# A change to a kernel

A Trainium2 kernel in raw Bass. Each change is traced through the code before it is run; then its result is given, and at the end why.

## The inputs

From the reference program:

~~~python
kernel_name = 'mk_sandwich_d1_jaxref_r8_36f747'
~~~

The reference program's inputs, by name, type and shape:

~~~text
L0_attn_x: float32 [16, 256, 128]
L0_attn_Wqkv: float32 [384, 128]
L0_attn_bqkv: float32 [384]
L0_attn_Wout: float32 [128, 128]
L0_attn_bout: float32 [128]
L0_attn_Wimp: float32 [1, 128]
L0_attn_bimp: float32 [1]
L0_attn_Walpha: float32 [16, 128]
L0_attn_balpha: float32 [16]
L0_attn_spike_threshold: float32 []
L0_attn_log_k: float32 [16]
L0_attn_qk_scale: float32 []
L0_ffn_Wr: float32 [8, 128]
L0_ffn_W1: float32 [8, 128, 512]
L0_ffn_b1: float32 [8, 512]
L0_ffn_Wo: float32 [512, 128]
L0_ffn_bo: float32 [128]
L0_ffn_gamma: float32 [128]
L0_ffn_beta: float32 [128]
~~~

## The kernel

This version passes the check below. Parts that the changes do not touch are left out, as marked.

~~~python
from contextlib import ExitStack
from math import factorial
import concourse.bass as bass
from concourse import mybir
ALU = mybir.AluOpType
ACT = mybir.ActivationFunctionType
F32 = mybir.dt.float32
F16 = mybir.dt.float16
BF16 = mybir.dt.bfloat16
AX = mybir.AxisListType.X
ds = bass.ds
P = 128
LN_EPS = 1e-5
FFN_EPS = 1e-12
M_MIN = 1.00000095367431640625
HS = 16.0
WS = 64.0
MASKED = -1e30
def sandwich(nc, x, w_all, b_all, wout, bout, thr, log_k, qk_scale, wr, w1, b1, wo, bo, gamma, beta, out):
    N, C = x.shape
    H = log_k.shape[1]
    D = C // H
    NE, _, FI = w1.shape
    NP_ = w_all.shape[1]
    NT = N // P
    TB = 2
    NB = NT // TB
    FC = FI // P
    QI, KI, VI, II, AI = 0, C, 2 * C, 3 * C, 3 * C + 1
    G4 = 4
    NG = NT // G4
    CH = 1024
# ... lines 33 to 38 left out
    YW = H // 2 * (D + 1)
# ... lines 40 to 48 left out
    with ctx:
# ... lines 50 to 53 left out
        def sem(name):
            return ctx.enter_context(nc.semaphore(name))
        xin = sb("xin", [P, NT, C])
        yatt = xin
        big = sb("big", [P, NT * NP_])
        proj = big[:, :].rearrange("p (t n) -> p t n", n=NP_)
        oma = proj[:, :, AI:AI + H]
        acf = sb("acf", [P, NT, H])
        spk = sb("spk", [P, NT])
        gfac = sb("gfac", [P, NT, 2, H])
        tmt = sb("tmt", [P, NT, 2, H])
# ... lines 65 to 75 left out
        rin = sb("rin", [P, TB * H])
# ... lines 77 to 80 left out
        sc1 = sb("sc1", [P, 4])
        st6 = sb("st6", [P, NT, 6])
        mu = sb("mu", [P, NT])
        var = sb("var", [P, NT])
        tmp = sb("tmp", [P, 2, NT])
        nmr = sb("nmr", [P, NT])
# ... lines 87 to 89 left out
        sq = zaf[:, 0:nvec * D].rearrange("p (v d) -> p v d", d=D)
        s7 = zbf[:, 0:nvec]
        nrm = zbf[:, nvec:2 * nvec]
        mk = zbf[:, 2 * nvec:3 * nvec]
        xn = zaf[:, nvec * D:nvec * D + 2 * G4 * C].rearrange("p (u t n) -> p u t n", u=2, t=G4)
        xnt = zbf[:, 3 * nvec:3 * nvec + 2 * G4 * C].rearrange("p (u n) -> p u n", u=2)
        acc = zbf[:, 5 * nvec:6 * nvec]
        sig = zaf[:, nvec * D + 2 * G4 * C:nvec * D + 2 * G4 * C + NT * (H + 1)].rearrange("p (t n) -> p t n", n=H + 1)
        o = nvec * D + 2 * G4 * C + NT * (H + 1)
        wall = zaf[:, o:o + NP_]
        ball = zaf[:, o + NP_:o + 2 * NP_]
# ... lines 101 to 106 stand in the diff
        o += FC * C
        wouts = big[:, o:o + C]
        o += C
        wrs = big[:, o:o + NE]
# ... lines 111 to 123 left out
        w1h = big[:, o:o + NE * FI // 2].bitcast(F16).rearrange("p (e f) -> p e f", e=NE)
        o += NE * FI // 2
        b16 = big[0:LO + NE, o:o + FI // 2].bitcast(F16)
        o += FI // 2
        ht16 = big[:, o:o + 2 * GT].bitcast(F16).rearrange("p (u s n) -> p u s n", u=2, s=2)
# ... lines 129 to 136 stand in the diff
        br = zaf[:, NT * C:2 * NT * C].rearrange("p (t n) -> p t n", n=C)
        hln = zaf[:, 2 * NT * C:3 * NT * C].rearrange("p (t n) -> p t n", n=C)
        ycp = zbf[:, 0:2 * GC].rearrange("p (u n) -> p u n", u=2)
        ytr = zbf[:, 2 * GC:4 * GC].rearrange("p (u n) -> p u n", u=2)
        hs = ycp
# ... lines 142 to 153 left out
        rank = zbf[:, 4 * GC + 256:4 * GC + 256 + NE]
        score = [ps(f"score{n}", [P, CH]) for n in range(2)]
        tra = [ps(f"tra{n}", [P, 512]) for n in range(2)]
        bld = ps("bld", [P, 8 * P], F16)
# ... lines 158 to 164 stand in the diff
        stat_ok = sem("stat_ok")
        root_ok = sem("root_ok")
        rstd_ok = sem("rstd_ok")
        xn_ok = sem("xn_ok")
        xnt_ps = sem("xnt_ps")
        xnt_ok = sem("xnt_ok")
        proj_ps = sem("proj_ps")
        proj_ok = sem("proj_ok")
        dve_a = sem("dve_a")
        act_a = sem("act_a")
        act_p = sem("act_p")
        fac_ok = sem("fac_ok")
# ... lines 177 to 200 left out
        xc_in = sem("xc_in")
        c_tr = sem("c_tr")
        c_ev = sem("c_ev")
        c_pj = sem("c_pj")
        ao_ok = sem("ao_ok")
# ... lines 206 to 208 left out
        h_tr = sem("h_tr")
# ... lines 210 to 224 left out
        hs_ok = sem("hs_ok")
        hln_ok = sem("hln_ok")
        tm_ps = sem("tm_ps")
        stat_c = sem("stat_c")
        root_c = sem("root_c")
        rstd_c = sem("rstd_c")
        nrm_ok = sem("nrm_ok")
        bn_ok = sem("bn_ok")
        dve_b = sem("dve_b")
        x1_ok = sem("x1_ok")
# ... lines 235 to 238 left out
        h16_ok = sem("h16_ok")
        oh_zero = sem("oh_zero")
        ln_step = sem("ln_step")
        stat_g = sem("stat_g")
# ... lines 243 to 248 stand in the diff
        EUC, HYP = 0, 1
# ... lines 250 to 261 stand in the diff
            sp.dma_start(wrs, wr).then_inc(wc_in, 16)
            sp.dma_start(w1s, w1.rearrange("e p f -> p e f")).then_inc(wc_in, 16)
            sp.dma_start(wos, wo.rearrange("(k p) n -> p k n", p=P)).then_inc(wc_in, 16)
            sp.dma_start(b1s[0:NE, :], b1).then_inc(wc_in, 16)
            sp.dma_start(b1s[LO:LO + NE, :], b1).then_inc(wc_in, 16)
            sp.dma_start(bos, bo.broadcast_to([P, C])).then_inc(wc_in, 16)
            sp.dma_start(gams, gamma.broadcast_to([P, C])).then_inc(wc_in, 16)
            sp.dma_start(bets, beta.broadcast_to([P, C])).then_inc(wc_in, 16)
            sp.wait_ge(t_ps, NB * HALVES)
            sp.dma_start(x1, xv).then_inc(xc_in, 16)
            ov = out.rearrange("(t p) n -> p t n", p=P)
            with sp.Fori(0, NG) as n:
                sp.wait_ge(fin_ok, n + 1)
                sp.dma_start(ov[:, ds(n * G4, G4), :], x1[:, ds(n * G4, G4), :]).then_inc(out_ok, 16)
            sp.wait_ge(out_ok, 16 * NG)
        def reuse(eng, signal, count):
            if not (isinstance(count, int) and count <= 0):
                eng.wait_ge(signal, count)
        def groups(eng, group):
            group(0, 0)
            group(1, 1)
            with eng.Fori(1, NG // 2) as i:
                group(i * 2, 0)
                group(i * 2 + 1, 1)
        def expert_groups(eng, group):
            group(0, 0)
            group(1, 1)
            with eng.Fori(1, NG // 2 - 1) as i:
                group(i * 2, 0)
                group(i * 2 + 1, 1)
            group(NG - 2, 0)
            group(NG - 1, 1, last=True)
# ... lines 294 to 308 left out
        def _(pool):
# ... lines 310 to 323 left out
            def tokens(b):
# ... lines 325 to 346 left out
                for t in range(TB):
                    for side in range(2):
                        src = vec[:, t, 2 * side:2 * side + 2, :, :].rearrange("p a h d -> p (a h) d")
                        src = src.unsqueeze(2).broadcast_to([P, 2 * H, 2, D])
                        dst = stk[:, t, 2 * side:2 * side + 2, :, :, :].rearrange("p a h s d -> p (a h) s d")
# ... lines 352 to 360 left out
                high, low, src = views[-1]
# ... lines 362 to 364 left out
            def factors(b, par, first):
                if not first:
                    pool.wait_ge(x_ok, (b - 1) * NC_)
                nc.gpsimd.tensor_copy(acb[:, par, :].rearrange("p (t h) -> p t h", h=H),
                                      acf[:, ds(b * TB, TB), :]).then_inc(v_ok, 1)
# ... lines 370 to 377 left out
            def subtract(b, par, c):
                tt = CHUNKS[c][0]
                pool.wait_ge(sc_ok, b * NC_ + c + 1)
                pool.sem_inc(seen)
                for h, col, width in heads_of(c):
                    v = za[:, par, c, col:col + width]
                    last = nc.gpsimd.tensor_scalar(v, v, -1.0, mxs[:, par, tt * H + h:tt * H + h + 1],
                                                   ALU.mult, ALU.add)
                last.then_inc(sub_ok, 1)
            def add_roots(s, par, c):
# ... lines 388 to 393 stand in the diff
                    tokens(s + 1)
                for c in range(NC_):
                    if has_prev:
                        subtract(s - 1, 1 - par, c)
# ... lines 398 to 404 left out
            def scaled_halves(w, high, low, k0):
                nc.gpsimd.tensor_scalar(w, w, WS, 0.0, ALU.mult, ALU.add).then_inc(w16_step, 1)
                pool.wait_ge(w16_step, k0 + 1)
                nc.gpsimd.tensor_scalar(high, w, 1.0, 0.0, ALU.mult, ALU.add).then_inc(w16_step, 1)
# ... lines 409 to 415 left out
            nc.gpsimd.tensor_scalar(b16[0:NE, :], b1s[0:NE, :], WS, 0.0, ALU.mult, ALU.add).then_inc(w16_ok, 1)
            scaled_halves(b1s[LO:LO + NE, :], b_low, b_low, 3).then_inc(w16_ok, 1)
            pool.wait_ge(w16_ok, 3)
            def group2(n, u):
                pool.wait_ge(hs_ok, n + 1)
                nc.gpsimd.tensor_copy(hln[:, ds(n * G4, G4), :],
                                      hs[:, u, :].rearrange("p (t n) -> p t n", n=C)).then_inc(hln_ok, 1)
            groups(pool, group2)
        @block.tensor
# ... lines 425 to 443 stand in the diff
                for g in range(4):
                    for t in range(TB):
                        src = stk[:, t, 2 * side + kind, 4 * g:4 * g + 4, :, :].rearrange("p h s d -> p (h s d)")
                        last = nc.tensor.transpose(bld[:, (g * TB + t) * P:(g * TB + t + 1) * P], src, ident16[:, :])
# ... lines 448 to 494 left out
            def attend(b, par, c):
# ... lines 496 to 499 left out
                for j in range(2):
# ... lines 501 to 503 left out
                    for g in quads:
                        h = 4 * g + rows[j]
                        half, place = divmod(h, H // 2)
# ... lines 507 to 594 left out
            pe.wait_ge(proj_ok, NT)
# ... lines 596 to 601 left out
            attend(NB - 1, 1, 4)
            turn(NB - 1, 1, 5)
            attend(NB - 1, 1, 5)
            pe.wait_ge(y_ok, NB - 1)
# ... lines 606 to 624 stand in the diff
                    pe.wait_ge(hs_ok, n + 1)
                    reuse(pe, oht_ok, n)
                    for k in range(G4):
                        last = nc.tensor.transpose(bldf[:, k * P:(k + 1) * P], hs[:, u, k * P:(k + 1) * P],
                                                   ident[:, :])
                    last.then_inc(h_tr, 1)
                elif part == 1:
                    pe.wait_ge(h_ev, n + 1)
                    for k in range(G4):
                        last = nc.tensor.matmul(bldf[:, k * NE:(k + 1) * NE], hts[:, u, k * P:(k + 1) * P], wrs,
                                                start=True, stop=True)
                    last.then_inc(lg_ps, 1)
                else:
                    pe.wait_ge(oh_ok, n + 1)
                    pe.sem_inc(seen)
                    for k in range(G4):
                        last = nc.tensor.transpose(bldf[0:OW, k * P:(k + 1) * P], oh[:, u, k, :], ident[:, :])
                    last.then_inc(oh_tr, 1)
# ... lines 643 to 683 left out
            def expert_group(n, u, last=False):
                up(n, u, last)
                down(n)
                if not last:
                    biases(n + 1, 1 - u)
# ... lines 689 to 695 left out
        @block.scalar
        def _(act):
            act.wait_ge(dve_a, 1)
            nc.scalar.activation(curv[:, 1, :], curv[:, 0, :], ACT.Exp).then_inc(act_a, 1)
# ... lines 700 to 726 stand in the diff
                                     ACT.Copy).then_inc(opd_ok, 1)
            def log(s, par, c):
                if c < ZV:
                    act.wait_ge(z_ok, s * ZV + c + 1)
# ... lines 731 to 733 left out
            def exps(b, c):
                for j in range(2):
# ... lines 736 to 738 left out
                    nc.scalar.activation(pt[:, k % 4, :], tra[j][:, :], ACT.Exp, scale=-1.0).then_inc(exp_ok, 1)
# ... lines 740 to 743 left out
            def step(s, par, has_prev=True, has_two=True, work=True, build=True):
                if work:
                    for c in range(NC_):
# ... lines 747 to 749 left out
                        nc.scalar.activation(za[:, par, c, :], zb[:, c, :], ACT.Sqrt,
                                             scale=0.5 / (HS * HS)).then_inc(s1_ok, 1)
                        act.wait_ge(s1_ok, s * NC_ + c + 1)
                        nc.scalar.activation(zb[:, c, :], zb[:, c, :], ACT.Sqrt, bias=1.0,
                                             scale=0.5 / (HS * HS)).then_inc(s_ok, 1)
# ... lines 755 to 764 left out
                for c in range(NC_):
# ... lines 766 to 770 left out
                        evac(1 - par, HYP, 1, 4 * s + 5)
                    if has_prev and c < 5:
                        exps(s - 1, c)
                    if has_two and c == 0:
# ... lines 775 to 808 stand in the diff
                nc.scalar.activation(oht[:, u, :], bldf[0:OW, :], ACT.Copy).then_inc(oht_ok, 1)
            def gelu(n):
                reuse(act, dn_ps, n)
                for f in range(FC):
                    act.wait_ge(pre_ps, n * FC + f + 1)
                    nc.scalar.activation(gel[:, f, :], [score[0][:, 0:512], score[0][:, 512:1024], score[1][:, 0:512],
                                                        score[1][:, 512:1024]][f], ACT.Gelu,
                                         scale=1.0 / WS).then_inc(gel_ok, 1)
            def polish(n):
                for half in range(2):
                    act.wait_ge(stat_g, n * 2 + half + 1)
                    nc.scalar.activation(gnmr, gvar, ACT.Sqrt).then_inc(root_g, 1)
                    act.wait_ge(rstd_g, n * 2 + half + 1)
                    act.sem_inc(seen)
                    for k in range(G4):
                        v = br[:, ds(n * G4 + k, 1), :].rearrange("p a n -> p (a n)")
                        last = nc.scalar.activation(v, v, ACT.Identity, scale=gvar[:, k:k + 1], bias=gnmr[:, k:k + 1])
# ... lines 826 to 841 stand in the diff
            with act.Fori(1, NG // 2 - 1) as i:
                expert_group(i * 2, 0)
                expert_group(i * 2 + 1, 1)
            expert_group(NG - 2, 0, feeds=False)
# ... lines 846 to 848 left out
        def _(dve):
            V = nc.vector
            count_a = [0]
            def link(ins):
                count_a[0] += 1
                ins.then_inc(dve_a, 1)
                dve.wait_ge(dve_a, count_a[0])
            count_c = [0]
            def link_c(ins):
# ... lines 858 to 860 left out
            def moments(eps, chain, stats=(st6, mu, var, tmp[:, 0, :], tmp[:, 1, :])):
                st, m, v, t0, t1 = stats
                chain(V.tensor_tensor(m[:, :], st[:, :, 1], st[:, :, 4], ALU.add))
                chain(V.tensor_tensor(t0, st[:, :, 1], st[:, :, 4], ALU.subtract))
                chain(V.tensor_tensor(t1, st[:, :, 2], st[:, :, 5], ALU.add))
                chain(V.tensor_scalar(m[:, :], m[:, :], 0.5, None, ALU.mult))
                chain(V.scalar_tensor_tensor(t0, t0, 0.25, t0, ALU.mult, ALU.mult))
                chain(V.scalar_tensor_tensor(t0, t1, 1.0 / C, t0, ALU.mult, ALU.add))
                return V.tensor_scalar(v[:, :], t0, eps, None, ALU.add)
            def inverses(chain, stats=(mu, var, nmr)):
                m, v, r = stats
                chain(V.reciprocal(v[:, :], r[:, :]))
                return V.scalar_tensor_tensor(r[:, :], m[:, :], -1.0, v[:, :], ALU.mult, ALU.mult)
# ... lines 874 to 877 left out
            link(V.tensor_scalar(curv[:, 3, :], curv[:, 3, :], 1e-30, None, ALU.add))
            link(V.reciprocal(curv[:, 3, :], curv[:, 3, :]))
            link(V.scalar_tensor_tensor(curv[:, 2, :], curv[:, 2, :], 1e-30, curv[:, 3, :], ALU.add, ALU.mult))
            link(V.tensor_tensor(curv[:, 2, :], curv[:, 2, :], curv[:, 1, :], ALU.mult))
# ... lines 882 to 893 stand in the diff
                dve.wait_ge(dve_b, count_b[0])
            count_b = [0]
            link_b(V.tensor_scalar(curv[:, 2, :], curv[:, 2, :], 1e-6, None, ALU.add))
            link_b(V.reciprocal(curv[:, 2, :], curv[:, 2, :]))
            link_b(V.tensor_scalar(curv[:, 2, :], curv[:, 2, :], -4.0, None, ALU.mult))
# ... lines 899 to 950 stand in the diff
                    if c < ZV:
                        dve.wait_ge(z_ok, (s - 1) * ZV + c + 1)
                    else:
                        dve.wait_ge(zp_ok, (s - 1) * ZP + c - ZV + 1)
                V.tensor_scalar(zb[:, c, :], bank2[:, :], M_MIN * HS * HS, -HS * HS, ALU.max,
                                ALU.add).then_inc(w_ok, 1)
            def normalise(b):
                dve.wait_ge(ytr_ps, b + 1)
                V.reciprocal(rin[:, :], yv[:, :, D]).then_inc(yn_step, 1)
                dve.wait_ge(yn_step, b * 2 + 1)
                rv = rin[:, :].rearrange("p (t h) -> p t h", h=H)
                V.tensor_tensor(rv, rv, spk[:, ds(b * TB, TB)].unsqueeze(2).broadcast_to([P, TB, H]),
                                ALU.mult).then_inc(yn_step, 1)
                dve.wait_ge(yn_step, b * 2 + 2)
                V.tensor_tensor(yatt[:, ds(b * TB, TB), :].rearrange("p t (h d) -> p (t h) d", d=D), yv[:, :, 0:D],
                                rin[:, :].unsqueeze(2).broadcast_to([P, TB * H, D]), ALU.mult).then_inc(y_ok, 1)
# ... lines 967 to 999 left out
                        add_roots(s, par, n)
            steps(dve, step)
            normalise(NB - 1)
# ... lines 1003 to 1015 stand in the diff
                                bouts.unsqueeze(1).broadcast_to([P, G4, C]), ALU.add).then_inc(ao_ok, 1)
                dve.wait_ge(ao_ok, n + 1)
                for k in range(G4):
# ... lines 1019 to 1050 stand in the diff
                    dve.wait_ge(h_tr, n + 1)
                    V.tensor_copy(hts[:, u, :], bldf[:, :]).then_inc(h_ev, 1)
                    dve.wait_ge(h_ev, n + 1)
                    V.tensor_copy(ht16[:, u, 0, :], hts[:, u, :]).then_inc(h16_ok, 1)
                    dve.wait_ge(h16_ok, n * 2 + 1)
                    V.tensor_tensor(ht16[:, u, 1, :], hts[:, u, :], ht16[:, u, 0, :], ALU.subtract).then_inc(h16_ok, 1)
                    return
                dve.wait_ge(lg_ps, n + 1)
                V.tensor_copy(lg, bldf[:, 0:G4 * NE].rearrange("p (t e) -> p t e", e=NE)).then_inc(oh_step, 1)
                dve.wait_ge(oh_step, n * OS + 1)
                V.tensor_reduce(lgm, lg, AX, ALU.max).then_inc(oh_step, 1)
                dve.wait_ge(oh_step, n * OS + 2)
                V.tensor_tensor(lg, lg, lgm.unsqueeze(2).broadcast_to([P, G4, NE]), ALU.is_equal).then_inc(oh_step, 1)
                dve.wait_ge(oh_step, n * OS + 3)
                V.tensor_tensor(eqr, lg, rank.unsqueeze(1).broadcast_to([P, G4, NE]), ALU.mult).then_inc(oh_step, 1)
                dve.wait_ge(oh_step, n * OS + 4)
                V.tensor_reduce(eqm, eqr, AX, ALU.max).then_inc(oh_step, 1)
                dve.wait_ge(oh_step, n * OS + 5)
                V.tensor_tensor(ohb[:, u, :, :], eqr, eqm.unsqueeze(2).broadcast_to([P, G4, NE]),
                                ALU.is_equal).then_inc(oh_step, 1)
                for first in (0, LO):
                    last = V.tensor_tensor(oh[:, u, :, first:first + NE], eqr,
                                           eqm.unsqueeze(2).broadcast_to([P, G4, NE]), ALU.is_equal)
                last.then_inc(oh_ok, 1)
            def select(n, u, experts):
                dve.wait_ge(h16_ok, (n + 1) * 2)
                for e in experts:
                    dve.wait_ge(mk_ps, n * NE + e + 1)
                    if e < 2:
                        reuse(dve, pre_ps, n * FC)
                    else:
                        dve.wait_ge(xe_used, n * (NE - 1) + e - 1)
                    V.tensor_tensor(xte[:, e % 2, :, :], ht16[:, u, :, :],
                                    tra[e % 2][:, :].unsqueeze(1).broadcast_to([P, 2, GT]),
                                    ALU.mult).then_inc(xe_ok, 1)
            def finish(n):
                dve.wait_ge(dn_ps, n + 1)
                g = br[:, ds(n * G4, G4), :]
                V.tensor_tensor(g, yps[:, :].rearrange("p (t n) -> p t n", n=C),
                                bos.unsqueeze(1).broadcast_to([P, G4, C]), ALU.add).then_inc(yf_ok, 1)
                dve.wait_ge(yf_ok, n + 1)
                dve.wait_ge(hln_ok, n + 1)
                V.tensor_tensor(g, g, hln[:, ds(n * G4, G4), :], ALU.add).then_inc(yr_ok, 1)
                dve.wait_ge(yr_ok, n + 1)
                stats(n)
            def stats(n):
                dve.sem_inc(seen)
                for k in range(G4):
# ... lines 1099 to 1157 stand in the diff
    import numpy as np
    import concourse.bacc as bacc
    from concourse import mybir as _mybir
    from concourse.bass_utils import run_bass_kernel_spmd
# ... lines 1162 to 1191 left out
~~~

## The check

Each version is built for the chip and then run in the instruction-level simulator with its race detector on. The run must end, and the outputs must be finite and agree with the reference within bounds. A version can fail by a data race, a semaphore race, a deadlock, NaN or inf, wrong values, a read of memory that it has not written, or a refusal by the build. The simulator fills memory that was never written with NaN and refuses most reads of bytes that still belong to an earlier tile.

## Change 1, to the kernel above

~~~diff
--- before.py
+++ after.py
@@ -101,6 +101,7 @@
         o += 2 * NP_
         lk = zaf[:, o:o + H]
         curv = zaf[:, o + H:o + 5 * H].rearrange("p (k h) -> p k h", h=H)
+        PARTS = [(slice(a, b), slice(a * 2 * H, b * 2 * H)) for a, b in ((0, G4), (G4, NT))]
         w1s = big[:, 0:NE * FI].rearrange("p (e f) -> p e f", e=NE)
         o = NE * FI
         wos = big[:, o:o + FC * C].rearrange("p (k n) -> p k n", k=FC)
@@ -129,8 +130,10 @@
         o += 2 * GT
         gst = big[:, o:o + G4 * 6].rearrange("p (t n) -> p t n", n=6)
         o += G4 * 6
-        gmu, gvar, gnmr, gt0, gt1 = (big[:, o + n * G4:o + (n + 1) * G4] for n in range(5))
-        o += 5 * G4
+        pst = big[:, o:o + G4 * 6].rearrange("p (t n) -> p t n", n=6)
+        o += G4 * 6
+        gmu, gvar, gnmr, gt0, gt1, pmu, pvar, pnmr, pt0, pt1 = (big[:, o + n * G4:o + (n + 1) * G4] for n in range(10))
+        o += 10 * G4
         assert o <= NT * NP_
         GC = G4 * C
         x1 = zaf[:, 0:NT * C].rearrange("p (t n) -> p t n", n=C)
@@ -158,7 +161,7 @@
         yps = ps("yps", [P, 512])
         bldf = bld[:, :].bitcast(F32)
         yv = bldf[:, 0:TB * H * (D + 1)].rearrange("p (v d) -> p v d", d=D + 1)
-        x_in = sem("x_in")
+        x_in = [sem("x_in0"), sem("x_in1")]
         wa_in = sem("wa_in")
         cn_in = sem("cn_in")
         const_ok = sem("const_ok")
@@ -243,6 +246,11 @@
         root_g = sem("root_g")
         rstd_g = sem("rstd_g")
         nrm_g = sem("nrm_g")
+        nrm_p = sem("nrm_p")
+        stat_p = sem("stat_p")
+        root_p = sem("root_p")
+        rstd_p = sem("rstd_p")
+        pre_step = sem("pre_step")
         block = ctx.enter_context(nc.Block())
         seen = sem("seen")
         CONSTS = 8
@@ -250,12 +258,14 @@
         @block.sync
         def _(sp):
             xv = x.rearrange("(t p) n -> p t n", p=P)
-            sp.dma_start(xin[:, :, :], xv).then_inc(x_in, 16)
-            sp.dma_start(wall[:, :], w_all).then_inc(wa_in, 16)
-            sp.dma_start(ball[:, :], b_all.broadcast_to([P, NP_])).then_inc(wa_in, 16)
             sp.dma_start(lk[:, :], log_k.broadcast_to([P, H])).then_inc(cn_in, 16)
             sp.dma_start(sc1[:, 0:1], thr.broadcast_to([P, 1])).then_inc(cn_in, 16)
             sp.dma_start(sc1[:, 1:2], qk_scale.broadcast_to([P, 1])).then_inc(cn_in, 16)
+            for half in range(2):
+                t = slice(half * NT // 2, (half + 1) * NT // 2)
+                sp.dma_start(xin[:, t, :], xv[:, t, :]).then_inc(x_in[half], 16)
+            sp.dma_start(wall[:, :], w_all).then_inc(wa_in, 16)
+            sp.dma_start(ball[:, :], b_all.broadcast_to([P, NP_])).then_inc(wa_in, 16)
             sp.wait_ge(v_ok, 2 * NB)
             sp.dma_start(wouts, wout).then_inc(wc_in, 16)
             sp.dma_start(bouts, bout.broadcast_to([P, C])).then_inc(wc_in, 16)
@@ -388,6 +398,8 @@
                 pool.wait_ge(s_ok, s * NC_ + c + 1)
                 nc.gpsimd.tensor_tensor(za[:, par, c, :], za[:, par, c, :], zb[:, c, :], ALU.add).then_inc(zp_ok, 1)
             def step(s, par, has_prev=True, has_two=True, work=True, build=True):
+                if has_prev and not has_two:
+                    pool.wait_ge(fac_ok, 2)
                 if work:
                     factors(s, par, not has_prev)
                 if build:
@@ -425,19 +437,25 @@
         def _(pe):
             pe.wait_ge(const_ok, CONSTS)
             pe.wait_ge(wa_in, 32)
-            def group3(n, u):
+            def turn_x(n, u):
                 pe.wait_ge(xn_ok, n + 1)
-                reuse(pe, xnt_ok, n)
+                reuse(pe, xnt_ok, n - 1)
                 for k in range(G4):
                     last = nc.tensor.transpose(tra[u][:, k * P:(k + 1) * P], xn[:, u, k, :], ident[:, :])
                 last.then_inc(xnt_ps, 1)
+            def project_x(n, u):
                 pe.wait_ge(xnt_ok, n + 1)
                 for k in range(G4):
-                    reuse(pe, proj_ok, n * G4)
+                    reuse(pe, proj_ok, (n - 1) * G4 + k + 1)
                     nc.tensor.matmul(score[k // 2][:, (k % 2) * 512:(k % 2) * 512 + NP_],
                                      xnt[:, u, k * P:(k + 1) * P], wall[:, :],
                                      start=True, stop=True).then_inc(proj_ps, 1)
-            groups(pe, group3)
+            def group_a(n, u, last=False):
+                if not last:
+                    turn_x(n + 1, 1 - u)
+                project_x(n, u)
+            turn_x(0, 0)
+            expert_groups(pe, group_a)
             def fill(b, kind, side, idx):
                 pe.wait_ge(tok_ok, b + 1)
                 pe.wait_ge(opd_ok, idx)
@@ -606,19 +624,23 @@
             untangle(NB - 1, 4 * NB)
             pe.wait_ge(sc_ok, NB * NC_)
             pe.wait_ge(wc_in, 16 * 10)
-            def group4(n, u):
+            def turn_y(n, u):
                 pe.wait_ge(c_cp, n + 1)
-                reuse(pe, c_ev, n)
+                reuse(pe, c_ev, n - 1)
                 for k in range(G4):
                     last = nc.tensor.transpose(tra[u][:, k * P:(k + 1) * P], ycp[:, u, k * P:(k + 1) * P], ident[:, :])
                 last.then_inc(c_tr, 1)
+            def group_c(n, u, last=False):
+                if not last:
+                    turn_y(n + 1, 1 - u)
                 pe.wait_ge(c_ev, n + 1)
-                reuse(pe, ao_ok, n)
+                reuse(pe, ao_ok, n - 1)
                 for k in range(G4):
-                    last = nc.tensor.matmul(score[u][:, k * P:(k + 1) * P], ytr[:, u, k * P:(k + 1) * P], wouts,
+                    done = nc.tensor.matmul(score[u][:, k * P:(k + 1) * P], ytr[:, u, k * P:(k + 1) * P], wouts,
                                             start=True, stop=True)
-                last.then_inc(c_pj, 1)
-            groups(pe, group4)
+                done.then_inc(c_pj, 1)
+            turn_y(0, 0)
+            expert_groups(pe, group_c)
             pre_bank = [score[0][:, 0:512], score[0][:, 512:1024], score[1][:, 0:512], score[1][:, 512:1024]]
             def route(n, u, part):
                 if part == 0:
@@ -700,27 +722,51 @@
             nc.scalar.activation(sc1[:, 2:3], sc1[:, 1:2], ACT.Exp, scale=-1.0).then_inc(act_a, 1)
             act.wait_ge(act_a, 1)
             nc.scalar.activation(curv[:, 2, :], curv[:, 1, :], ACT.Ln, bias=1.0).then_inc(act_a, 1)
-            act.wait_ge(stat_ok, 1)
-            nc.scalar.activation(nmr[:, :], var[:, :], ACT.Sqrt).then_inc(root_ok, 1)
-            def group5(n, u):
-                act.wait_ge(rstd_ok, 1)
-                reuse(act, xnt_ps, n)
+            def root_x(half):
+                act.wait_ge(stat_ok, half + 1)
+                t = slice(half * NT // 2, (half + 1) * NT // 2)
+                nc.scalar.activation(nmr[:, t], var[:, t], ACT.Sqrt).then_inc(root_ok, 1)
+            def norm_x(n, u, half):
+                act.wait_ge(rstd_ok, half + 1)
+                reuse(act, xnt_ps, n - 1)
                 for k in range(G4):
                     last = nc.scalar.activation(
                         xn[:, u, k, :], xin[:, ds(n * G4 + k, 1), :].rearrange("p a n -> p (a n)"), ACT.Identity,
                         scale=var[:, ds(n * G4 + k, 1)], bias=nmr[:, ds(n * G4 + k, 1)])
                 last.then_inc(xn_ok, 1)
-            groups(act, group5)
-            with act.Fori(0, NG) as n:
+            def squares(n):
                 act.wait_ge(proj_ok, (n + 1) * G4)
                 nc.scalar.activation(
                     sq[:, ds(n * (G4 * 2 * H), G4 * 2 * H), :].rearrange("p (t v) d -> p t (v d)", t=G4),
                     proj[:, ds(n * G4, G4), 0:2 * C], ACT.Square).then_inc(act_p, 1)
-            act.wait_ge(dve_a, 8)
-            nc.scalar.activation(nrm, nrm, ACT.Sqrt).then_inc(root_ok, 1)
-            act.wait_ge(tm_ps, 1)
-            nc.scalar.activation(acc, acc, ACT.Sqrt, bias=1.0).then_inc(root_ok, 1)
-            nc.scalar.activation(sig, proj[:, :, II:II + H + 1], ACT.Exp, scale=-1.0).then_inc(root_ok, 1)
+            def factors(part):
+                t, v = PARTS[part]
+                act.wait_ge(dve_a, 8 + part)
+                nc.scalar.activation(nrm[:, v], nrm[:, v], ACT.Sqrt).then_inc(root_ok, 1)
+                act.wait_ge(tm_ps, part + 1)
+                nc.scalar.activation(acc[:, v], acc[:, v], ACT.Sqrt, bias=1.0).then_inc(root_ok, 1)
+                nc.scalar.activation(sig[:, t, :], proj[:, t, II:II + H + 1], ACT.Exp, scale=-1.0).then_inc(root_ok, 1)
+            def group_a(n, u, first=False, feeds=True):
+                act.wait_ge(xnt_ps, n + 1)
+                reuse(act, proj_ps, (n - 1) * G4)
+                nc.scalar.activation(xnt[:, u, :], tra[u][:, :], ACT.Copy).then_inc(xnt_ok, 1)
+                if not first:
+                    squares(n - 1)
+                if feeds:
+                    norm_x(n + 2, u, 1)
+            root_x(0)
+            norm_x(0, 0, 0)
+            norm_x(1, 1, 0)
+            root_x(1)
+            group_a(0, 0, first=True)
+            group_a(1, 1)
+            factors(0)
+            with act.Fori(1, NG // 2 - 1) as i:
+                group_a(i * 2, 0)
+                group_a(i * 2 + 1, 1)
+            group_a(NG - 2, 0, feeds=False)
+            group_a(NG - 1, 1, feeds=False)
+            squares(NG - 1)
             def evac(par, kind, side, idx):
                 act.wait_ge(fill_ok, idx + 1)
                 nc.scalar.activation(opd[:, par, 2 * side + kind, :, :].rearrange("p g n -> p (g n)"), bld[:, :],
@@ -775,34 +821,34 @@
                         feature_y(s - 2)
             evac(0, HYP, 0, 0)
             evac(0, HYP, 1, 1)
+            factors(1)
             steps(act, step)
             exps(NB - 1, 5)
             feature_y(NB - 1)
-            def group6(n, u):
+            def group_c(n, u):
                 act.wait_ge(c_tr, n + 1)
-                reuse(act, c_pj, n)
+                reuse(act, c_pj, n - 1)
                 nc.scalar.activation(ytr[:, u, :], tra[u][:, :], ACT.Copy).then_inc(c_ev, 1)
-            groups(act, group6)
-            def scaled(dst, src, t):
-                return nc.scalar.activation(dst, src.rearrange("p a n -> p (a n)"), ACT.Identity,
-                                            scale=var[:, ds(t, 1)], bias=nmr[:, ds(t, 1)])
-            def root(stage):
-                act.wait_ge(stat_c, stage + 1)
-                nc.scalar.activation(nmr[:, :], var[:, :], ACT.Sqrt).then_inc(root_c, 1)
-                act.wait_ge(rstd_c, stage + 1)
-            def in_place(stage):
-                with act.Fori(0, NG) as n:
-                    for k in range(G4):
-                        t = n * G4 + k
-                        last = scaled(br[:, ds(t, 1), :].rearrange("p a n -> p (a n)"), br[:, ds(t, 1), :], t)
-                    last.then_inc(nrm_ok, 1)
-            root(0)
-            in_place(0)
-            root(1)
-            def feed(n, u):
+            groups(act, group_c)
+            act.wait_ge(stat_c, 1)
+            nc.scalar.activation(nmr[:, :], var[:, :], ACT.Sqrt).then_inc(root_c, 1)
+            def norm_a(n):
+                act.wait_ge(rstd_c, 1)
                 for k in range(G4):
                     t = n * G4 + k
-                    last = scaled(hs[:, u, k * P:(k + 1) * P], x1[:, ds(t, 1), :], t)
+                    v = br[:, ds(t, 1), :].rearrange("p a n -> p (a n)")
+                    last = nc.scalar.activation(v, v, ACT.Identity, scale=var[:, ds(t, 1)], bias=nmr[:, ds(t, 1)])
+                last.then_inc(nrm_p, 1)
+            def root_p_of(n):
+                act.wait_ge(stat_p, n + 1)
+                nc.scalar.activation(pnmr, pvar, ACT.Sqrt).then_inc(root_p, 1)
+            def feed(n, u):
+                act.wait_ge(rstd_p, n + 1)
+                act.sem_inc(seen)
+                for k in range(G4):
+                    last = nc.scalar.activation(
+                        hs[:, u, k * P:(k + 1) * P], x1[:, ds(n * G4 + k, 1), :].rearrange("p a n -> p (a n)"),
+                        ACT.Identity, scale=pvar[:, k:k + 1], bias=pnmr[:, k:k + 1])
                 last.then_inc(hs_ok, 1)
             def route(n, u):
                 act.wait_ge(oh_tr, n + 1)
@@ -826,16 +872,22 @@
                     last.then_inc(nrm_g, 1)
             def expert_group(n, u, last=False, feeds=True, first=False):
                 if feeds:
-                    act.wait_ge(h_tr, n + 1)
-                    act.wait_ge(hln_ok, n + 1)
-                    feed(n + 2, u)
+                    norm_a(n + 2)
                 if not first:
                     polish(n - 1)
                 if not last:
                     route(n + 1, 1 - u)
+                if feeds:
+                    root_p_of(n + 2)
                 gelu(n)
-            feed(0, 0)
-            feed(1, 1)
+                if feeds:
+                    act.wait_ge(h_tr, n + 1)
+                    act.wait_ge(hln_ok, n + 1)
+                    feed(n + 2, u)
+            for n in range(2):
+                norm_a(n)
+                root_p_of(n)
+                feed(n, n)
             route(0, 0)
             expert_group(0, 0, first=True)
             expert_group(1, 1)
@@ -882,12 +934,6 @@
             link(V.scalar_tensor_tensor(curv[:, 2, :], lk[:, :], 0.0, curv[:, 2, :], ALU.max, ALU.add))
             n_before = count_a[0]
             assert n_before == 7
-            dve.wait_ge(x_in, 16)
-            with dve.Fori(0, NG) as n:
-                for k in range(G4):
-                    last = V.bn_stats(st6[:, ds(n * G4 + k, 1), :], xin[:, ds(n * G4 + k, 1), :])
-                last.then_inc(bn_ok, 1)
-            dve.wait_ge(bn_ok, NG)
             def link_b(ins):
                 count_b[0] += 1
                 ins.then_inc(dve_b, 1)
@@ -899,52 +945,73 @@
             link_b(V.tensor_scalar(sc1[:, 2:3], sc1[:, 2:3], 1.0, None, ALU.add))
             link_b(V.reciprocal(sc1[:, 2:3], sc1[:, 2:3]))
             link_b(V.tensor_scalar(sc1[:, 2:3], sc1[:, 2:3], 1.5, None, ALU.mult))
-            moments(LN_EPS, link_b).then_inc(stat_ok, 1)
-            dve.wait_ge(root_ok, 1)
-            inverses(link_b).then_inc(rstd_ok, 1)
+            def stats_x(half):
+                dve.wait_ge(x_in[half], 16)
+                with dve.Fori(half * NG // 2, (half + 1) * NG // 2) as n:
+                    for k in range(G4):
+                        last = V.bn_stats(st6[:, ds(n * G4 + k, 1), :], xin[:, ds(n * G4 + k, 1), :])
+                    last.then_inc(bn_ok, 1)
+                dve.wait_ge(bn_ok, (half + 1) * NG // 2)
+                t = slice(half * NT // 2, (half + 1) * NT // 2)
+                moments(LN_EPS, link_b, (st6[:, t], mu[:, t], var[:, t], tmp[:, 0, t], tmp[:, 1, t])).then_inc(stat_ok, 1)
+            def inverses_x(half):
+                t = slice(half * NT // 2, (half + 1) * NT // 2)
+                dve.wait_ge(root_ok, half + 1)
+                inverses(link_b, (mu[:, t], var[:, t], nmr[:, t])).then_inc(rstd_ok, 1)
+            stats_x(0)
+            inverses_x(0)
+            stats_x(1)
+            inverses_x(1)
             dve.wait_ge(wa_in, 32)
-            def group7(n, u):
-                dve.wait_ge(xnt_ps, n + 1)
-                reuse(dve, proj_ps, n * G4)
-                V.tensor_copy(xnt[:, u, :], tra[u][:, :]).then_inc(xnt_ok, 1)
+            def bias_x(n, u):
                 for k in range(G4):
                     dve.wait_ge(proj_ps, n * G4 + k + 1)
                     V.tensor_tensor(proj[:, ds(n * G4 + k, 1), :].rearrange("p a n -> p (a n)"),
                                     score[k // 2][:, (k % 2) * 512:(k % 2) * 512 + NP_], ball[:, :],
                                     ALU.add).then_inc(proj_ok, 1)
-            groups(dve, group7)
+            def factors(part):
+                t, v = PARTS[part]
+                roots = 2 + 3 * part
+                s7p, nrmp, mkp, accp, sigp = s7[:, v], nrm[:, v], mk[:, v], acc[:, v], sig[:, t, :]
+                link_b(V.tensor_reduce(s7p, sq[:, v, 1:D], AX, ALU.add))
+                link_b(V.tensor_tensor(mkp, s7p, sq[:, v, 0], ALU.subtract))
+                V.tensor_tensor(nrmp, s7p, sq[:, v, 0], ALU.add).then_inc(dve_a, 1)
+                dve.wait_ge(root_ok, roots + 1)
+                link_b(V.tensor_scalar(nrmp, nrmp, 1e-12, None, ALU.max))
+                link_b(V.reciprocal(nrmp, nrmp))
+                link_b(V.tensor_scalar(nrmp, nrmp, sc1[:, 2:3], None, ALU.mult))
+                link_b(V.tensor_tensor(mkp, mkp, nrmp, ALU.mult))
+                link_b(V.tensor_tensor(mkp, mkp, nrmp, ALU.mult))
+                link_b(V.tensor_scalar(mkp, mkp, 1e-8, None, ALU.max))
+                link_b(V.tensor_scalar(accp, mkp, 1.0 / factorial(15), None, ALU.mult))
+                for k in range(6, 0, -1):
+                    link_b(V.scalar_tensor_tensor(accp, accp, 1.0 / factorial(2 * k + 1), mkp, ALU.add, ALU.mult))
+                link_b(V.scalar_tensor_tensor(nrmp, accp, 1.0, nrmp, ALU.add, ALU.mult))
+                link_b(V.tensor_tensor(accp, nrmp, nrmp, ALU.mult))
+                V.tensor_tensor(accp, accp, s7p, ALU.mult).then_inc(tm_ps, 1)
+                nv = nrmp.rearrange("p (t q h) -> p t q h", q=2, h=H)
+                for qk, sign in ((0, -HS), (1, HS)):
+                    link_b(V.tensor_scalar(gfac[:, t, qk, :], nv[:, :, qk, :], sign, None, ALU.mult))
+                dve.wait_ge(root_ok, roots + 3)
+                link_b(V.tensor_scalar(tmt[:, t, :, :].rearrange("p t q h -> p (t q h)"), accp, HS, None, ALU.mult))
+                link_b(V.tensor_scalar(sigp, sigp, 1.0, None, ALU.add))
+                link_b(V.reciprocal(sigp, sigp))
+                link_b(V.tensor_scalar(spk[:, t], sigp[:, :, 0], sc1[:, 0:1], None, ALU.is_gt))
+                link_b(V.tensor_scalar(oma[:, t, :], sigp[:, :, 1:], -float(D) ** -0.5, float(D) ** -0.5,
+                                       ALU.mult, ALU.add))
+                V.tensor_tensor(acf[:, t, :], sigp[:, :, 1:],
+                                curv[:, 2:3, :].broadcast_to([P, t.stop - t.start, H]), ALU.mult).then_inc(fac_ok, 1)
+                dve.wait_ge(fac_ok, part + 1)
+            bias_x(0, 0)
+            bias_x(1, 1)
+            dve.wait_ge(act_p, 1)
+            factors(0)
+            with dve.Fori(1, NG // 2) as i:
+                bias_x(i * 2, 0)
+                bias_x(i * 2 + 1, 1)
             dve.wait_ge(act_p, NG)
             dve.wait_ge(proj_ok, NT)
-            link_b(V.tensor_reduce(s7, sq[:, :, 1:D], AX, ALU.add))
-            link_b(V.tensor_tensor(mk, s7, sq[:, :, 0], ALU.subtract))
-            V.tensor_tensor(nrm, s7, sq[:, :, 0], ALU.add).then_inc(dve_a, 1)
-            dve.wait_ge(root_ok, 2)
-            link_b(V.tensor_scalar(nrm, nrm, 1e-12, None, ALU.max))
-            link_b(V.reciprocal(nrm, nrm))
-            link_b(V.tensor_scalar(nrm, nrm, sc1[:, 2:3], None, ALU.mult))
-            link_b(V.tensor_tensor(mk, mk, nrm, ALU.mult))
-            link_b(V.tensor_tensor(mk, mk, nrm, ALU.mult))
-            link_b(V.tensor_scalar(mk, mk, 1e-8, None, ALU.max))
-            link_b(V.tensor_scalar(acc, mk, 1.0 / factorial(15), None, ALU.mult))
-            for k in range(6, 0, -1):
-                link_b(V.scalar_tensor_tensor(acc, acc, 1.0 / factorial(2 * k + 1), mk, ALU.add, ALU.mult))
-            link_b(V.scalar_tensor_tensor(nrm, acc, 1.0, nrm, ALU.add, ALU.mult))
-            link_b(V.tensor_tensor(acc, nrm, nrm, ALU.mult))
-            link_b(V.tensor_tensor(acc, acc, s7, ALU.mult))
-            nv = nrm.rearrange("p (t q h) -> p t q h", q=2, h=H)
-            for qk, sign in ((0, -HS), (1, HS)):
-                link_b(V.tensor_scalar(gfac[:, :, qk, :], nv[:, :, qk, :], sign, None, ALU.mult))
-            V.tensor_copy(rin[:, 0:1], sc1[:, 2:3]).then_inc(tm_ps, 1)
-            dve.wait_ge(root_ok, 4)
-            link_b(V.tensor_scalar(tmt[:, :, :, :].rearrange("p t q h -> p (t q h)"), acc, HS, None, ALU.mult))
-            link_b(V.tensor_scalar(sig, sig, 1.0, None, ALU.add))
-            link_b(V.reciprocal(sig, sig))
-            link_b(V.tensor_scalar(spk[:, :], sig[:, :, 0], sc1[:, 0:1], None, ALU.is_gt))
-            link_b(V.tensor_scalar(oma[:, :, :], sig[:, :, 1:], -float(D) ** -0.5, float(D) ** -0.5,
-                                   ALU.mult, ALU.add))
-            V.tensor_tensor(acf[:, :, :], sig[:, :, 1:], curv[:, 2:3, :].broadcast_to([P, NT, H]),
-                            ALU.mult).then_inc(fac_ok, 1)
-            dve.wait_ge(fac_ok, 1)
+            factors(1)
             def floor(s, c, bank2, has_prev):
                 dve.wait_ge(m_ps, s * NC_ + c + 1)
                 if has_prev:
@@ -1003,13 +1070,10 @@
             V.memset(oh, 0.0).then_inc(oh_zero, 1)
             dve.wait_ge(oh_zero, 1)
             dve.wait_ge(wc_in, 16 * 10)
-            def group8(n, u, first=False):
-                if not first:
-                    reuse(dve, c_tr, n - 1)
+            def stage_y(n, u):
+                reuse(dve, c_tr, n - 1)
                 V.tensor_copy(ycp[:, u, :].rearrange("p (t n) -> p t n", n=C),
                               yatt[:, ds(n * G4, G4), :]).then_inc(c_cp, 1)
-                if not first:
-                    project(n - 1, 1 - u)
             def project(n, u):
                 dve.wait_ge(c_pj, n + 1)
                 V.tensor_tensor(br[:, ds(n * G4, G4), :], score[u][:, 0:512].rearrange("p (t n) -> p t n", n=C),
@@ -1019,32 +1083,55 @@
                     last = V.bn_stats(st6[:, ds(n * G4 + k, 1), :], br[:, ds(n * G4 + k, 1), :])
                 last.then_inc(bn_ok, 1)
             dve.wait_ge(y_ok, NB)
-            group8(0, 0, first=True)
-            group8(1, 1)
-            with dve.Fori(1, NG // 2) as i:
-                group8(i * 2, 0)
-                group8(i * 2 + 1, 1)
-            project(NG - 1, 1)
+            stage_y(0, 0)
+            stage_y(1, 1)
+            def group_c(n, u, feeds=True):
+                if feeds:
+                    stage_y(n + 2, u)
+                project(n, u)
+            group_c(0, 0)
+            group_c(1, 1)
+            with dve.Fori(1, NG // 2 - 1) as i:
+                group_c(i * 2, 0)
+                group_c(i * 2 + 1, 1)
+            group_c(NG - 2, 0, feeds=False)
+            group_c(NG - 1, 1, feeds=False)
             dve.wait_ge(bn_ok, 2 * NG)
-            moments(LN_EPS, link_c).then_inc(stat_c, 1)
-            dve.wait_ge(root_c, 1)
-            inverses(link_c).then_inc(rstd_c, 1)
-            dve.wait_ge(xc_in, 16)
-            with dve.Fori(0, NG) as n:
-                dve.wait_ge(nrm_ok, n + 1)
-                V.tensor_tensor(x1[:, ds(n * G4, G4), :], x1[:, ds(n * G4, G4), :], br[:, ds(n * G4, G4), :],
-                                ALU.add).then_inc(x1_ok, 1)
-                dve.wait_ge(x1_ok, n + 1)
-                for k in range(G4):
-                    last = V.bn_stats(st6[:, ds(n * G4 + k, 1), :], x1[:, ds(n * G4 + k, 1), :])
-                last.then_inc(bn_ok, 1)
-            dve.wait_ge(bn_ok, 3 * NG)
             moments(LN_EPS, link_c).then_inc(stat_c, 1)
             for e in range(NE):
                 last = V.memset(rank[:, e:e + 1], float(NE - e))
             link_c(last)
-            dve.wait_ge(root_c, 2)
+            dve.wait_ge(root_c, 1)
             inverses(link_c).then_inc(rstd_c, 1)
+            dve.wait_ge(xc_in, 16)
+            PS = 9
+            def counted(signal, base):
+                count = [base]
+                def chain(ins):
+                    count[0] = count[0] + 1
+                    ins.then_inc(signal, 1)
+                    dve.wait_ge(signal, count[0])
+                return chain
+            def prepare(n, part):
+                xg = x1[:, ds(n * G4, G4), :]
+                if part == 0:
+                    dve.wait_ge(nrm_p, n + 1)
+                    V.tensor_tensor(xg, xg, br[:, ds(n * G4, G4), :], ALU.add).then_inc(x1_ok, 1)
+                elif part == 1:
+                    chain = counted(pre_step, n * PS)
+                    dve.wait_ge(x1_ok, n + 1)
+                    dve.sem_inc(seen)
+                    for k in range(G4):
+                        last = V.bn_stats(pst[:, k:k + 1, :], x1[:, ds(n * G4 + k, 1), :])
+                    chain(last)
+                    chain(moments(LN_EPS, chain, (pst, pmu, pvar, pt0, pt1)))
+                    V.tensor_copy(pnmr, pvar).then_inc(stat_p, 1)
+                else:
+                    dve.wait_ge(root_p, n + 1)
+                    inverses(counted(pre_step, n * PS + 8), (pmu, pvar, pnmr)).then_inc(rstd_p, 1)
+            for n in range(2):
+                for part in range(3):
+                    prepare(n, part)
             OS = 6
             def route(n, u, part):
                 if part == 0:
@@ -1099,59 +1186,57 @@
                     last = V.bn_stats(gst[:, k:k + 1, :], br[:, ds(n * G4 + k, 1), :])
                 last.then_inc(bn_ok, 1)
             LS = 16
-            def linked(base):
-                count = [base]
-                def chain(ins):
-                    count[0] = count[0] + 1
-                    ins.then_inc(ln_step, 1)
-                    dve.wait_ge(ln_step, count[0])
-                return chain
             gstats = (gst, gmu, gvar, gt0, gt1)
             ginv = (gmu, gvar, gnmr)
             def polish(n, part):
                 g = br[:, ds(n * G4, G4), :]
                 base = n * LS
                 if part == 0:
-                    dve.wait_ge(bn_ok, 3 * NG + n * 2 + 1)
-                    moments(FFN_EPS, linked(base), gstats).then_inc(stat_g, 1)
+                    dve.wait_ge(bn_ok, 2 * NG + n * 2 + 1)
+                    moments(FFN_EPS, counted(ln_step, base), gstats).then_inc(stat_g, 1)
                 elif part == 1:
                     dve.wait_ge(root_g, n * 2 + 1)
-                    inverses(linked(base + 6), ginv).then_inc(rstd_g, 1)
+                    inverses(counted(ln_step, base + 6), ginv).then_inc(rstd_g, 1)
                 elif part == 2:
-                    chain = linked(base + 7)
+                    chain = counted(ln_step, base + 7)
                     dve.wait_ge(nrm_g, n * 2 + 1)
                     chain(V.tensor_tensor(g, g, gams.unsqueeze(1).broadcast_to([P, G4, C]), ALU.mult))
                     chain(V.tensor_tensor(g, g, bets.unsqueeze(1).broadcast_to([P, G4, C]), ALU.add))
                     stats(n)
-                    dve.wait_ge(bn_ok, 3 * NG + n * 2 + 2)
+                    dve.wait_ge(bn_ok, 2 * NG + n * 2 + 2)
                     moments(LN_EPS, chain, gstats).then_inc(stat_g, 1)
                 elif part == 3:
                     dve.wait_ge(root_g, n * 2 + 2)
-                    inverses(linked(base + 15), ginv).then_inc(rstd_g, 1)
+                    inverses(counted(ln_step, base + 15), ginv).then_inc(rstd_g, 1)
                 else:
                     dve.wait_ge(nrm_g, n * 2 + 2)
                     V.tensor_tensor(x1[:, ds(n * G4, G4), :], x1[:, ds(n * G4, G4), :], g, ALU.add).then_inc(fin_ok, 1)
-            def expert_group(n, u, last=False, first=False):
+            def expert_group(n, u, last=False, first=False, feeds=True):
                 for part, e in enumerate(range(2, 7)):
                     select(n, u, (e,))
                     if not first:
                         polish(n - 1, part)
+                    if feeds and part == 0:
+                        prepare(n + 2, 0)
                     if not last and part in (1, 3):
                         route(n + 1, 1 - u, part // 2)
+                    if feeds and part == 4:
+                        prepare(n + 2, 1)
                 select(n, u, (7,))
                 if not last:
-                    select(n + 1, 1 - u, (0, 1))
+                    select(n + 1, 1 - u, (0,))
+                if feeds:
+                    prepare(n + 2, 2)
+                if not last:
+                    select(n + 1, 1 - u, (1,))
                 finish(n)
-            route(0, 0, 0)
-            route(0, 0, 1)
-            select(0, 0, (0, 1))
             expert_group(0, 0, first=True)
             expert_group(1, 1)
             with dve.Fori(1, NG // 2 - 1) as i:
                 expert_group(i * 2, 0)
                 expert_group(i * 2 + 1, 1)
-            expert_group(NG - 2, 0)
-            expert_group(NG - 1, 1, last=True)
+            expert_group(NG - 2, 0, feeds=False)
+            expert_group(NG - 1, 1, last=True, feeds=False)
             for part in range(5):
                 polish(NG - 1, part)
 def kernel(**inputs):
~~~

### Trace

1. Hunks in order.
- `PARTS` splits tiles into 0:4 and 4:NT, with matching vector slices.
- `pst`, `pmu`, `pvar`, `pnmr`, `pt0`, `pt1` join `big`; the assert stays.
- `x_in` becomes two semaphores. `nrm_p`, `stat_p`, `root_p`, `rstd_p` and `pre_step` are added.
- SP: constants load first, then x in two halves, then the weights.
- Pool `step`: a wait `fac_ok` >= 2 when `has_prev and not has_two`.
- PE: `turn_x`/`project_x` and `turn_y`/`group_c` pipeline one group ahead over `tra`, `score`.
- ACT: roots by half, `xnt` evacuation moved here, `factors(0)` early and `factors(1)` after two `evac` calls. The tail has `norm_a`, `root_p_of` and `feed` per group.
- DVE: `stats_x`, `bias_x`, `factors(part)`, `stage_y`, `group_c`, `prepare`, and `counted` for `linked`. `bn_ok` bases go from 3*NG to 2*NG, `expert_group` gains `feeds`, and three calls before `expert_group(0, 0, first=True)` are deleted.

2. x halves. `stats_x(0)` waits `x_in[0]` >= 16, which one DMA gives in full; the second half has its own semaphore, so the increments do not mix. `bn_ok` reaches NG/2, then NG. `stat_ok` reaches 1, 2; `root_x(half)` waits half+1, `rstd_ok` likewise. The later `root_ok` increments begin in `factors(0)`, giving 3, 4, 5. ACT reaches `factors(0)` after `group_a(1, 1)`, whose `norm_x(3, 1, 1)` waits `rstd_ok` >= 2, so DVE has already passed its `root_ok` waits. This one holds.

3. PE and ACT start. `turn_x(0)`, `turn_x(1)`, `project_x(0)` waits `xnt_ok` >= 1. ACT `group_a(0)` waits `xnt_ps` >= 1, copies `tra[0]` to `xnt[0]`, then runs `norm_x(2, 0, 1)`, which overwrites `xn[0]` after `xnt_ps` >= 1. Does `turn_x(2)` overwrite `tra[0]` too early? It waits `xnt_ok` >= 1, the evacuation of group 0. Does `group_a(2)` overwrite `xnt[0]` early? It waits `proj_ps` >= 4, so group 0's matmuls are done. `project_x(1)` at k=0 waits `proj_ok` >= 1, so bank 0 has been read, and at k=3 waits 4. In the last pair, `feeds=False` stops `norm_x` at NG-1. The banks are guarded.

4. Split factors. DVE runs `bias_x(0)` and `bias_x(1)`, then waits `act_p` >= 1. ACT's `squares(0)` sits in `group_a(1)` and needs `proj_ok` >= 4, already supplied. DVE then gives `dve_a` = 8, and ACT waits 8 and gives `root_ok` = 3. DVE waits `roots + 1` = 3, gives `tm_ps` = 1, and ACT gives 4 and 5; DVE waits 5. For part 1 the values are `dve_a` = 9, `root_ok` 6 and 8, and `fac_ok` 2. Before `factors(1)`, ACT needs two `evac` calls, which need batch 0 tokens. Batch 0 and batch 1 use tiles 0 to 3, inside PARTS[0], while Pool waits `fac_ok` >= 2 before building batch 2. The placement of `stk` and `vec`, and Pool's first waits, are left out, so their overlap with `sq` is not decided here.

5. Output projection. `stage_y(0)`, `stage_y(1)`, then `group_c(0)` stages 2 after `c_tr` >= 1 and projects 0. PE `turn_y(2)` waits `c_cp` >= 3 and `c_ev` >= 1; `group_c(2)` waits `ao_ok` >= 1 before `score[0]`. ACT's `ytr[0]` for n=2 waits `c_pj` >= 1. The bank reader on DVE for `score[0]` at n=0 is covered by `ao_ok` >= 1. `bn_ok` reaches 2*NG, matching its wait.

6. Per-group preparation. `prepare(0, 0)` waits `nrm_p` >= 1. Part 1 chains one step for the statistics, six inside `moments`, and one for its final instruction: eight. `inverses` chains one, from base n*9+8, so PS = 9 fits. Is `pnmr` written by both DVE and ACT? DVE's copy gives `stat_p`, on which ACT's Sqrt waits; DVE's `inverses` waits `root_p`. ACT: `norm_a(0)`, `root_p_of(0)`, `feed(0, 0)`, then the same for 1. DVE's parts for n=0 and 1 match. For n=1, `pvar` is rewritten only after `nrm_p` >= 2, and `norm_a(1)` follows `feed(0)` on ACT's FIFO; the semaphore comes from an instruction later in that strict queue. That order is sufficient here. In the swapped copy `pnmr` becomes `pvar`, and Sqrt overwrites it, so the values survive.

7. The deleted calls. The old stream ran `route(0, 0, 0)`, `route(0, 0, 1)` and `select(0, 0, (0, 1))` before the first `expert_group`. Are they issued somewhere else now? After the preparation loop come `OS = 6` and definitions; the new tail's first DVE call is `expert_group(0, 0, first=True)`. The new hunk's lines count to its stated 57 with no such call among them, so nothing restores them there.

8. Inside `expert_group(0, 0, first=True)` on DVE, part=0, e=2: the first call is `select(0, 0, (2,))`. It opens with `dve.wait_ge(h16_ok, (n + 1) * 2)`, i.e. >= 2. Who increments `h16_ok`? Printed increments are only in DVE `route(n, u, 0)`: the copy into `ht16[:, u, 0, :]` and the subtraction, with the exact wait `h16_ok >= n*2+1` between them leaving no room for another source. The first `route` in the new stream is `route(1, 1, 0)`, at part 1, behind this wait in DVE's own stream. So `h16_ok` is 0 and DVE stops for good.

9. Is a second engine able to help? PE's `route(0, 0, 1)` waits `h_ev` >= 1, also incremented only by the missing DVE call. ACT's `route(0, 0)` waits `oh_tr` >= 1, which needs `oh_ok` from DVE. All three stall, as does SP on `fin_ok` >= 1. Even past it, `route(1, ...)` would wait on counts such as `oh_step` >= OS+1 that group 0 never supplied.

10. Remaining polish counts: `bn_ok` 2*NG + n*2 + 1 and + 2 agree with `finish` and `stats`, since the third NG block is gone. `ln_step` bases keep LS = 16. These close but are never reached.

11. Weighing: the front-end pipelining holds in the printed lines, with some uncertainty about the unseen Pool buffers. The missing group-0 routing stops DVE on `h16_ok` on every schedule. An earlier overlap is only possible, while this stall is certain, so the forecast is a deadlock at the first expert group.

Verdict before the run: it deadlocks (chance of passing: 2 in 100).

### Result

The version deadlocked.

~~~text
DeadlockException: Deadlock detected!
simulate(): machine quiescent with 33 timeline(s) still parked — deadlock:
  core 0 I-2777: parked on SemWait { wait: SyncWait { sync_type: semaphore, id: 150, ant_name: Some("h_ev"), wait_mode: sem_ge_imm, wait_value: Some(1), wait_reg: None }, receive_overhead_ns: 29 }
  core 0 I-4919: parked on SemWait { wait: SyncWait { sync_type: semaphore, id: 153, ant_name: Some("oh_tr"), wait_mode: sem_ge_imm, wait_value: Some(1), wait_reg: None }, receive_overhead_ns: 8 }
[cut]
~~~

## Trying a fix

Steps 7 to 9 found this. The printed part of the cut message has `h_ev` at `Some(1)`, PE's `route(0, 0, 1)` wait, and `oh_tr` at `Some(1)`, ACT's `route(0, 0)` wait. A repair must reissue DVE's three group-0 calls after preparation and before its first `expert_group`.

~~~diff
--- before.py
+++ after.py
@@ -1231,4 +1231,7 @@
                     select(n + 1, 1 - u, (1,))
                 finish(n)
+            route(0, 0, 0)
+            route(0, 0, 1)
+            select(0, 0, (0, 1))
             expert_group(0, 0, first=True)
             expert_group(1, 1)
~~~

The calls supply `h_ev` 1, `h16_ok` 2, `oh_step` 6 and `oh_ok` 1, then the first two `xe_ok` increments. Preparation of groups 0 and 1 needs none of them, so the order closes no cycle. The later counts in `prepare`, `polish` and `route` agree. The remaining risk is a race or wait cycle in the interleaved expert groups, where PE's `up` and `down` are left out. A pass is the likelier result. Chance of passing: 86 in 100.

The patched version passed the check.

The run confirms that the group-0 lead-in was what the version lacked; the patched version was not run on a chip. The patch cures the fault: the calls give `h16_ok` to DVE itself and `h_ev` and `oh_ok` to PE, whose transposes after `oh_ok` give ACT its `oh_tr`. It takes back no part of what the change set out to do, since the three calls stood there before. The new `prepare` counts passed along with it, but no run tested them alone. No other printed place needs mending.

## Why change 1 failed

The deciding rule comes from the code: a wait whose only increment was deleted, or stands later in its own stream, never ends. Before the change, the three group-0 calls ahead of DVE's first `expert_group` supplied its first waits, because its body routes only group n + 1. On a chip the waits are equally unsatisfiable; the Trainium skill's page on debugging hangs lists an unsatisfiable set of semaphore waits as a cause of hangs.

The trace in hindsight. The forecast of a deadlock was right. Steps 7 and 8 decided it, and step 9 named both waits that the message prints. DVE's own wait on `h16_ok` is not in the printed part of the message; it follows from the code.

Recounted: part 1 of `prepare` chains 1 + 6 + 1 = 8 and `inverses` 1 more, so 9 fits; `root_ok` runs 1 and 2, then 3 to 5, then 6 to 8.

Step 4 left Pool's buffers open because lines are left out. The patched version passed, which settles that doubt for the simulator only. Step 6 rested the reuse of `pvar` on ACT queue order; the patched version keeps that order without a further wait and passed the race detector.

To carry over. When a change rewrites the lead-in before a software-pipelined loop, check on every engine that the first group's calls are still issued, because the loop body only routes group n + 1. For each first-trip wait, find an increment that does not stand behind it.
